# A change to a kernel

A Trainium2 kernel in Tile for eight cores. Each change is traced through the code before it is run; then its result is given, and at the end why.

## The inputs

From the reference program:

~~~python
kernel_name = 'mk_adaln_ffn_d1_seqx_r4_936328'
_drawn_inputs = setup_float32
def setup_float32(seed: int=0):
    np.random.seed(seed)
    _w = jnp.asarray
    def _rec_inputs():
        import jax
        import jax.numpy as jnp
        _rk = jax.random.key(0)
        x = -1.394e-06 + 0.9999 * jax.random.normal(jax.random.fold_in(_rk, 1), (16, 256, 512), jnp.float32)
        _lenS = 256 - jax.random.randint(jax.random.fold_in(_rk, 7), (16,), 0, max(1, 256 // 4) + 1, jnp.int32)
        _lenS2 = 256 - jax.random.randint(jax.random.fold_in(_rk, 8), (16,), 0, max(1, 256 // 4) + 1, jnp.int32)
        cond_2048 = -0.00499425 + 1.0058 * jax.random.normal(jax.random.fold_in(_rk, 11), (16, 512), jnp.float32)
        return (x, cond_2048)
    x, cond_2048 = _rec_inputs()
    def _L0_cond_setup():
        import jax, jax.numpy as jnp
        import numpy as np
        B, T, D = (16, 128, 512)
        key = jax.random.key(0)
        k0, k1, k2, k3 = jax.random.split(key, 4)
        scale = 1.0 / np.sqrt(D)
        return {'initial_state': jax.random.normal(k0, (B, D), jnp.float32), 'inputs': jax.random.normal(k1, (B, T, D), jnp.float32), 'W_ih': jax.random.normal(k2, (D, 3 * D), jnp.float32) * scale, 'W_hh': jax.random.normal(k3, (D, 3 * D), jnp.float32) * scale, 'b_ih': jnp.zeros((3 * D,), jnp.float32), 'b_hh': jnp.zeros((3 * D,), jnp.float32)}
    _L0_cond_all = _L0_cond_setup()
    _L0_cond_in = {k: v for k, v in _L0_cond_all.items() if k in ('W_ih', 'W_hh', 'b_ih', 'b_hh')}
    del _L0_cond_all
    def _L0_ffn_setup():
        import jax, jax.numpy as jnp
        import numpy as np
        TOP_K = 2
        key = jax.random.key(0)
        ks = jax.random.split(key, 5)
        B, T, D, E, H = (4, 512, 512, 8, 352)
        s = 1.0 / np.sqrt(D)
        sh = 1.0 / np.sqrt(H)
        return {'x': jax.random.normal(ks[0], (B, T, D), dtype=jnp.float32), 'Wg': jax.random.normal(ks[1], (E, D), dtype=jnp.float32) * s, 'W1': jax.random.normal(ks[2], (E, H, D), dtype=jnp.float32) * s, 'W2': jax.random.normal(ks[3], (E, H, D), dtype=jnp.float32) * s, 'W3': jax.random.normal(ks[4], (E, D, H), dtype=jnp.float32) * sh}
    _L0_ffn_all = _L0_ffn_setup()
    _L0_ffn_in = {k: v for k, v in _L0_ffn_all.items() if k in ('Wg', 'W1', 'W2', 'W3')}
    del _L0_ffn_all
    return {'x': x, 'cond_2048': cond_2048, 'L0_cond_W_ih': _L0_cond_in['W_ih'], 'L0_cond_W_hh': _L0_cond_in['W_hh'], 'L0_cond_b_ih': _L0_cond_in['b_ih'], 'L0_cond_b_hh': _L0_cond_in['b_hh'], 'L0_ffn_Wg': _L0_ffn_in['Wg'], 'L0_ffn_W1': _L0_ffn_in['W1'], 'L0_ffn_W2': _L0_ffn_in['W2'], 'L0_ffn_W3': _L0_ffn_in['W3']}
def setup_float32(seed=0):
    import zlib
    import numpy as np
    out = dict(_drawn_inputs(seed))
    spreads = {'L0_cond_b_ih': (0.0, 0.1), 'L0_cond_b_hh': (0.0, 0.323)}
    factors = {'cond_2048': 3.616}
    for name, (base, spread) in spreads.items():
        noise = np.random.default_rng([zlib.crc32(name.encode()), seed]).standard_normal(out[name].shape)
        drawn = base * np.exp(spread * noise) if base else spread * noise
        out[name] = jnp.asarray(drawn.astype(out[name].dtype))
    for name, factor in factors.items():
        out[name] = (out[name] * factor).astype(out[name].dtype)
    return out
def setup_inputs():
    return {k: jnp.asarray(v).astype(jnp.bfloat16) for k, v in setup_float32(0).items()}
~~~

## The kernel

This version passes the check below.

~~~python
import concourse.bass as bass
import concourse.tile as tile
from concourse import mybir
from concourse.masks import make_identity
ACT = mybir.ActivationFunctionType
OP = mybir.AluOpType
F32 = mybir.dt.float32
BF = mybir.dt.bfloat16
L = 8
C = 32
NB = 2
NC = NB * C
PASSES = 4
SGN = "aa"
TOL = 2.0 ** -14
def input_shard_spec():
    ax = ("core_a", "core_b", "hbm")
    return {"x": (ax, None, None), "cond_2048": (ax, None)}
def kernel(tc: tile.TileContext, ins: dict, outs: list) -> None:
    nc = tc.nc
    x, cond = ins["x"], ins["cond_2048"]
    wih, whh = ins["L0_cond_W_ih"], ins["L0_cond_W_hh"]
    bih, bhh = ins["L0_cond_b_ih"], ins["L0_cond_b_hh"]
    wg, w1, w2, w3 = ins["L0_ffn_Wg"], ins["L0_ffn_W1"], ins["L0_ffn_W2"], ins["L0_ffn_W3"]
    out = outs[0]
    NT = 22
    with tc.sbuf_pool(name="const", bufs=1) as cp, tc.sbuf_pool(name="work", bufs=2) as wp:
        w3g = tc.sbuf_pool(name="w3p", bufs=1)
        w3p = w3g.__enter__()
        stage = cp.tile([128, 128], BF, name="stage")
        nc.vector.memset(stage[:], 0.0)
        nc.scalar.dma_start(out=stage[0:8, :], in_=cond[:, :].rearrange("b (k p) -> (b k) p", p=128))
        nc.scalar.dma_start(out=stage[8:20, :], in_=bih[:].rearrange("(m p) -> m p", p=128))
        nc.scalar.dma_start(out=stage[20:32, :], in_=bhh[:].rearrange("(m p) -> m p", p=128))
        nc.scalar.dma_start(out=stage[32:64, :], in_=wg[:, :].rearrange("e (k p) -> (e k) p", p=128))
        xt = cp.tile([128, 4, 512], BF, name="xt")
        xf = x[:, :, :].rearrange("b t d -> (b t) d")
        for k in range(4):
            nc.sync.dma_start_transpose(out=xt[:, k, :], in_=xf[:, k * 128:(k + 1) * 128])
        wih_s = cp.tile([128, 4, 1536], BF, name="wih_s")
        whh_s = cp.tile([128, 4, 1536], BF, name="whh_s")
        last = None
        for k in range(4):
            nc.scalar.dma_start(out=wih_s[:, k, :], in_=wih[k * 128:(k + 1) * 128, :])
        for k in range(4):
            last = nc.scalar.dma_start(out=whh_s[:, k, :], in_=whh[k * 128:(k + 1) * 128, :])
        def late(i):
            tc.add_manual_dep(i.ins, last.ins.name, mybir.DependencyInfo(mybir.DependencyClass.Sync, mybir.DependencyReason.DATA), reason="recurrent weights first")
        w1t = cp.tile([128, 4, 2816], BF, name="w1t")
        w2t = cp.tile([128, 4, 2816], BF, name="w2t")
        w3t = cp.tile([128, NT, 512], BF, name="w3t")
        w1f = w1[:, :, :].rearrange("e h d -> (e h) d")
        w2f = w2[:, :, :].rearrange("e h d -> (e h) d")
        w1f = w1[:, :, :].rearrange("e h d -> (e h) d")
        w2f = w2[:, :, :].rearrange("e h d -> (e h) d")
        for k in range(4):
            late(nc.sync.dma_start_transpose(out=w1t[:, k, :], in_=w1f[:, k * 128:(k + 1) * 128]))
            late(nc.sync.dma_start_transpose(out=w2t[:, k, :], in_=w2f[:, k * 128:(k + 1) * 128]))
        w3n = []
        for k in range(4):
            t = w3p.tile([128, 8, 352], BF, name=f"w3n{k}")
            late(nc.sync.dma_start(out=t[:], in_=w3[:, k * 128:(k + 1) * 128, :].rearrange("e p h -> p e h")))
            w3n.append(t)
        for k in range(4):
            late(nc.sync.dma_start_transpose(out=w3t[:, :, k * 128:(k + 1) * 128],
                                        in_=w3n[k][:].rearrange("p e h -> p (e h)")))
        xres = cp.tile([128, 4, 512], BF, name="xres")
        xv = x[:, :, :].rearrange("b (c l) d -> (b c) l d", l=L)
        for lo in range(2):
            late(nc.sync.dma_start(out=xres[lo * 64:(lo + 1) * 64, :, :], in_=xv[:, lo:L:2, :]))
        ident = cp.tile([128, 128], BF, name="ident")
        make_identity(nc, ident[:])
        ones = cp.tile([128, 1], BF, name="ones")
        nc.vector.memset(ones[:], 1.0)
        iota8 = cp.tile([128, 8], F32, name="iota8")
        nc.gpsimd.iota(iota8[:], pattern=[[1, 8]], base=0, channel_multiplier=0,
                       allow_small_or_imprecise_dtypes=True)
        sel = cp.tile([128, 2816], BF, name="sel")
        nc.gpsimd.memset(sel[:], 1.0)
        nc.gpsimd.affine_select(out=sel[:], in_=sel[:], compare_op=OP.is_ge, fill=0.0, base=0,
                                pattern=[[1, 2816]], channel_multiplier=-352)
        nc.gpsimd.affine_select(out=sel[:], in_=sel[:], compare_op=OP.is_ge, fill=0.0, base=351,
                                pattern=[[-1, 2816]], channel_multiplier=352)
        hsx = [cp.tile([128, 4, NB, 34], BF, name=f"hsx{i}") for i in range(2)]
        for i in range(2):
            nc.vector.memset(hsx[i][:], 0.0)
        ha = cp.tile([128, 2, L, NC], BF, name="ha")
        hb = cp.tile([128, 2, L, NC], BF, name="hb")
        hh = [ha, hb]
        brz = cp.tile([128, 12], F32, name="brz")
        bhn = cp.tile([128, 4, NC], BF, name="bhn")
        wgt = cp.tile([128, 4, 8], BF, name="wgt")
        gi = cp.tile([128, 12, L, NC], BF, name="gi")
        with tc.psum_pool(name="ps0", bufs=1) as ps0, tc.psum_pool(name="ps1", bufs=4) as ps1:
            stp = ps0.tile([128, 128], BF, name="stp")
            nc.tensor.transpose(stp[:], stage[:], ident[:])
            nc.vector.tensor_copy(out=brz[:], in_=stp[:, 8:20])
            nc.vector.tensor_tensor(out=brz[:, 0:8], in0=brz[:, 0:8], in1=stp[:, 20:28], op=OP.add)
            for kt in range(4):
                nc.vector.tensor_copy(out=bhn[:, kt, :], in_=stp[:, 28 + kt:29 + kt].to_broadcast([128, NC]))
            nc.vector.tensor_copy(out=wgt[:], in_=stp[:, 32:64].rearrange("p (e k) -> p k e", k=4))
            for i in range(2):
                nc.vector.tensor_copy(out=hsx[i][:, :, :, 1], in_=stp[:, 0:8].rearrange("p (b k) -> p k b", k=4))
            for m in range(12):
                g = ps1.tile([128, 512], F32, name="g")
                for k in range(4):
                    nc.tensor.matmul(g[:], lhsT=wih_s[:, k, m * 128:(m + 1) * 128], rhs=xt[:, k, :],
                                     start=(k == 0), stop=(k == 3))
                src = g[:].rearrange("p (n l) -> p l n", l=L)
                if m % 2:
                    nc.vector.tensor_scalar(out=gi[:, m], in0=src, scalar1=brz[:, m:m + 1], scalar2=None, op0=OP.add)
                else:
                    nc.scalar.activation(out=gi[:, m], in_=src, func=ACT.Identity, bias=brz[:, m:m + 1])
        with tc.psum_pool(name="psg", bufs=1) as pg:
            def one_pass(prev, cur):
                for l in range(L):
                    with tc.manual_schedule(engines={mybir.EngineType.PE, mybir.EngineType.Activation, mybir.EngineType.DVE}):
                        step(prev, cur, l)
            def step(prev, cur, l):
                def hk(k):
                    if l == 0:
                        return prev[:, k, :, 1:33]
                    return hh[k // 2][:, k % 2, l - 1, :]
                def hold(X):
                    if l == 0:
                        return prev[:, 2 * X:2 * X + 2, :, 1:33]
                    return hh[X][:, :, l - 1, :].rearrange("p k (b c) -> p k b c", b=NB)
                ps = {}
                def inject(gname, X):
                    m0 = {"r": 0, "z": 4, "n": 8}[gname]
                    t = pg.tile([128, 2, NC], F32, name=f"p{gname}{X}")
                    ps[gname, X] = t
                    src = bhn[:, 2 * X:2 * X + 2, :] if gname == "n" else gi[:, m0 + 2 * X:m0 + 2 * X + 2, l, :]
                    nc.tensor.matmul(t[:], lhsT=ident[:], rhs=src, start=True, stop=False, skip_group_check=True)
                def mm(gname, X, ks):
                    m0 = {"r": 0, "z": 4, "n": 8}[gname] + 2 * X
                    for mi in range(2):
                        for k in ks:
                            nc.tensor.matmul(ps[gname, X][:, mi, :],
                                             lhsT=whh_s[:, k, (m0 + mi) * 128:(m0 + mi + 1) * 128],
                                             rhs=hk(k), start=False, stop=False, skip_group_check=True)
                KA, KB, KK = (0, 1), (2, 3), (0, 1, 2, 3)
                inject("r", 0)
                inject("n", 0)
                inject("r", 1)
                inject("z", 1)
                inject("z", 0)
                mm("r", 1, KA)
                mm("r", 0, KA)
                mm("n", 0, KA)
                mm("z", 0, KA)
                mm("r", 0, KB)
                mm("z", 0, KB)
                mm("n", 0, KB)
                mm("r", 1, KB)
                inject("n", 1)
                mm("n", 1, KA)
                mm("n", 1, KB)
                mm("z", 1, KB)
                mm("z", 1, KA)
                T = {}
                for X in range(2):
                    for nm in ("r", "z", "zc", "u", "n", "v", "w"):
                        T[nm, X] = wp.tile([128, 2, NC], BF, name=f"{nm}{X}")
                def sig(g, X, scale=1.0, dst=None):
                    nc.scalar.activation(out=T[dst or g, X][:], in_=ps[g, X][:], func=ACT.Sigmoid, scale=scale)
                def tanh(X):
                    nc.scalar.activation(out=T["n", X][:], in_=T["u", X][:], func=ACT.Tanh)
                def f4(a):
                    return a.rearrange("p k (b c) -> p k b c", b=NB)
                def umul(X):
                    nc.vector.tensor_tensor(out=T["u", X][:], in0=ps["n", X][:], in1=T["r", X][:], op=OP.mult)
                def uadd(X):
                    nc.vector.tensor_tensor(out=T["u", X][:], in0=T["u", X][:], in1=gi[:, 8 + 2 * X:10 + 2 * X, l, :], op=OP.add)
                def vmul(X):
                    nc.vector.tensor_tensor(out=f4(T["v", X][:]), in0=f4(T["z", X][:]), in1=hold(X), op=OP.mult)
                def wmul(X):
                    if SGN[X] == "s":
                        nc.vector.scalar_tensor_tensor(out=T["w", X][:], in0=T["z", X][:], scalar=1.0, in1=T["n", X][:],
                                                       op0=OP.subtract, op1=OP.mult)
                        return
                    nc.vector.tensor_tensor(out=T["w", X][:], in0=T["zc", X][:], in1=T["n", X][:], op=OP.mult)
                def hadd(X):
                    hop = OP.subtract if SGN[X] == "s" else OP.add
                    if l < L - 1:
                        nc.vector.tensor_tensor(out=hh[X][:, :, l, :], in0=T["v", X][:], in1=T["w", X][:], op=hop)
                    else:
                        nc.vector.tensor_tensor(out=cur[:, 2 * X:2 * X + 2, :, 2:34], in0=f4(T["v", X][:]),
                                                in1=f4(T["w", X][:]), op=hop)
                sig("r", 0)
                sig("r", 1)
                sig("z", 0)
                sig("z", 0, -1.0, "zc")
                umul(0)
                uadd(0)
                umul(1)
                vmul(0)
                uadd(1)
                tanh(0)
                sig("z", 1)
                sig("z", 1, -1.0, "zc")
                tanh(1)
                wmul(0)
                hadd(0)
                vmul(1)
                wmul(1)
                hadd(1)
            for p in range(PASSES):
                one_pass(hsx[(p + 1) % 2], hsx[p % 2])
            e0, e1 = hsx[0][:, :, :, 2:33], hsx[1][:, :, :, 2:33]
            d = wp.tile([128, 4, NB, 31], F32, name="d")
            q = wp.tile([128, 4, NB, 31], F32, name="q")
            qb = wp.tile([128, 4, NB, 31], BF, name="qb")
            nc.vector.tensor_tensor(out=d[:], in0=e1, in1=e0, op=OP.subtract)
            for k in range(4):
                nc.vector.scalar_tensor_tensor(out=q[:, k], in0=e1[:, k], scalar=-TOL, in1=e1[:, k], op0=OP.mult, op1=OP.mult)
            nc.vector.tensor_tensor(out=d[:], in0=d[:], in1=d[:], op=OP.mult)
            nc.vector.tensor_tensor(out=qb[:], in0=d[:], in1=q[:], op=OP.add)
            chk = pg.tile([1, NB, 31], F32, name="chk")
            for k in range(4):
                nc.tensor.matmul(chk[:], lhsT=ones[:], rhs=qb[:, k], start=(k == 0), stop=(k == 3))
            cm = wp.tile([1, 1], F32, name="cm")
            ci = wp.tile([1, 1], mybir.dt.int32, name="ci")
            nc.vector.tensor_reduce(out=cm[:], in_=chk[:], axis=mybir.AxisListType.XY, op=OP.max)
            nc.vector.tensor_scalar(out=cm[:], in0=cm[:], scalar1=0.0, scalar2=None, op0=OP.is_le)
            nc.vector.tensor_scalar(out=ci[:], in0=cm[:], scalar1=-1.0, scalar2=1.0, op0=OP.mult, op1=OP.add)
            flag = nc.values_load(ci[:], min_val=0, max_val=1)
            with tc.If(flag > 0):
                with tc.For_i(0, (C - PASSES) // 2, 1):
                    one_pass(hsx[1], hsx[0])
                    one_pass(hsx[0], hsx[1])
        for X in range(2):
            nc.vector.tensor_copy(out=hh[X][:, :, L - 1, :].rearrange("p k (b c) -> p k b c", b=NB),
                                  in_=hsx[1][:, 2 * X:2 * X + 2, :, 2:34])
        def hs(k):
            return hh[k // 2][:, k % 2].rearrange("p l n -> p (l n)")
        wt = cp.tile([128, 512], BF, name="wt")
        nc.gpsimd.memset(wt[:], 0.0)
        with tc.psum_pool(name="psr", bufs=1) as pr:
            sc = pr.tile([128, 4, 8], F32, name="sc")
            for j in range(4):
                for k in range(4):
                    nc.tensor.matmul(sc[:, j, :], lhsT=hs(k)[:, j * 128:(j + 1) * 128], rhs=wgt[:, k, :],
                                     start=(k == 0), stop=(k == 3), skip_group_check=True)
            scs = wp.tile([128, 4, 8], F32, name="scs")
            nc.vector.tensor_copy(out=scs[:], in_=sc[:])
            mx = wp.tile([128, 4, 8], F32, name="mx")
            ix = wp.tile([128, 4, 8], mybir.dt.uint32, name="ix")
            ixf = wp.tile([128, 4, 8], F32, name="ixf")
            for j in range(4):
                nc.vector.max(out=mx[:, j, :], in_=scs[:, j, :])
                nc.vector.max_index(out=ix[:, j, :], in_max=mx[:, j, :], in_values=scs[:, j, :])
            nc.vector.tensor_copy(out=ixf[:], in_=ix[:])
            dm = wp.tile([128, 4], F32, name="dm")
            pr1 = wp.tile([128, 4], F32, name="pr1")
            pr2 = wp.tile([128, 4], F32, name="pr2")
            nc.vector.tensor_tensor(out=dm[:], in0=mx[:, :, 0], in1=mx[:, :, 1], op=OP.subtract)
            nc.scalar.activation(out=pr1[:], in_=dm[:], func=ACT.Sigmoid)
            nc.scalar.activation(out=pr2[:], in_=dm[:], func=ACT.Sigmoid, scale=-1.0)
            wa = wp.tile([128, 4, 8], F32, name="wa")
            wb = wp.tile([128, 4, 8], F32, name="wb")
            for j in range(4):
                nc.vector.tensor_scalar(out=wa[:, j, :], in0=iota8[:], scalar1=ixf[:, j, 0:1], scalar2=pr1[:, j:j + 1],
                                        op0=OP.is_equal, op1=OP.mult)
                nc.vector.tensor_scalar(out=wb[:, j, :], in0=iota8[:], scalar1=ixf[:, j, 1:2], scalar2=pr2[:, j:j + 1],
                                        op0=OP.is_equal, op1=OP.mult)
            wc = wp.tile([128, 4, 8], BF, name="wc")
            nc.vector.tensor_tensor(out=wc[:], in0=wa[:], in1=wb[:], op=OP.add)
            wtp = pr.tile([8, 4, 128], BF, name="wtp")
            for j in range(4):
                nc.tensor.transpose(wtp[:, j, :], wc[:, j, :], ident[:])
            nc.vector.tensor_copy(out=wt[0:8, :], in_=wtp[:].rearrange("e j t -> e (j t)"))
        w3g.__exit__(None, None, None)
        evg = tc.sbuf_pool(name="evp", bufs=1, reuse_waits="tile")
        evp = evg.__enter__()
        ob = cp.tile([128, 4, 512], BF, name="ob")
        every = evp.tile([128, 8, 4, 512], BF, name="every")
        with tc.psum_pool(name="pe1", bufs=2) as p1, tc.psum_pool(name="pe2", bufs=1) as p2:
            gs = []
            for j in range(NT):
                pa = p1.tile([128, 512], F32, name="pa")
                pb = p1.tile([128, 512], F32, name="pb")
                pw = p2.tile([128, 512], F32, name="pw")
                sl = slice(j * 128, (j + 1) * 128)
                for k in range(4):
                    nc.tensor.matmul(pa[:], lhsT=w1t[:, k, sl], rhs=hs(k), start=(k == 0), stop=(k == 3))
                for k in range(4):
                    nc.tensor.matmul(pb[:], lhsT=w2t[:, k, sl], rhs=hs(k), start=(k == 0), stop=(k == 3))
                nc.tensor.matmul(pw[:], lhsT=sel[:, sl], rhs=wt[:], start=True, stop=True)
                s = wp.tile([128, 512], BF, name="s")
                nc.scalar.activation(out=s[:], in_=pa[:], func=ACT.Silu)
                g = cp.tile([128, 512], BF, name=f"g{j}")
                gs.append(g)
                nc.vector.tensor_tensor(out=s[:], in0=s[:], in1=pb[:], op=OP.mult)
                nc.vector.tensor_tensor(out=g[:], in0=s[:], in1=pw[:], op=OP.mult)
            for j in range(4):
                y = p2.tile([128, 512], F32, name=f"y{j % 2}")
                for t in range(NT):
                    nc.tensor.matmul(y[:], lhsT=gs[t][:, j * 128:(j + 1) * 128], rhs=w3t[:, t, :],
                                     start=(t == 0), stop=(t == NT - 1))
                nc.vector.tensor_tensor(out=ob[:, j, :], in0=y[:], in1=xres[:, j, :], op=OP.add)
            with tc.collective(replica_groups=[list(range(8))], shared_outs=[every[:]], sems=1) as cc:
                (recv,) = cc.sems
                cc.remote_dma_broadcast_einops(every[:], ob[:], remote_sem=recv, repeat="R p j f -> S p R j f")
                cc.wait_inc(recv, 16, acquire=[every[:]])
            ov = out[:, :, :].rearrange("(r b) (c l) d -> r (b c) l d", r=8, l=L)
            for r in range(8):
                for lo in range(2):
                    eng = nc.sync if lo == 0 else nc.scalar
                    eng.dma_start(out=ov[r, :, lo:L:2, :], in_=every[lo * 64:(lo + 1) * 64, r, :, :])
        evg.__exit__(None, None, None)
~~~

## The check

Each version is built for the chip and then run in the instruction-level simulator with its race detector on. The run must end, and the outputs must be finite and agree with the reference within bounds. A version can fail by a data race, a semaphore race, a deadlock, NaN or inf, wrong values, a read of memory that it has not written, or a refusal by the build. The simulator fills memory that was never written with NaN and refuses most reads of bytes that still belong to an earlier tile. Tile gives a tile its slot at its first write; tiles of one tag take their slots in the order in which the code first writes them, while other ready work may be reordered; a deadlock over slots is found when the kernel is built.

## Change 1, to the kernel above

~~~diff
--- before.py
+++ after.py
@@ -12,6 +12,7 @@
 NC = NB * C
 PASSES = 4
 SGN = "aa"
+CAP = 256
 TOL = 2.0 ** -14
 def input_shard_spec():
     ax = ("core_a", "core_b", "hbm")
@@ -23,9 +24,9 @@
     bih, bhh = ins["L0_cond_b_ih"], ins["L0_cond_b_hh"]
     wg, w1, w2, w3 = ins["L0_ffn_Wg"], ins["L0_ffn_W1"], ins["L0_ffn_W2"], ins["L0_ffn_W3"]
     out = outs[0]
-    NT = 22
+    NT = 24
     with tc.sbuf_pool(name="const", bufs=1) as cp, tc.sbuf_pool(name="work", bufs=2) as wp:
-        w3g = tc.sbuf_pool(name="w3p", bufs=1)
+        w3g = tc.sbuf_pool(name="gru", bufs=1)
         w3p = w3g.__enter__()
         stage = cp.tile([128, 128], BF, name="stage")
         nc.vector.memset(stage[:], 0.0)
@@ -33,12 +34,12 @@
         nc.scalar.dma_start(out=stage[8:20, :], in_=bih[:].rearrange("(m p) -> m p", p=128))
         nc.scalar.dma_start(out=stage[20:32, :], in_=bhh[:].rearrange("(m p) -> m p", p=128))
         nc.scalar.dma_start(out=stage[32:64, :], in_=wg[:, :].rearrange("e (k p) -> (e k) p", p=128))
-        xt = cp.tile([128, 4, 512], BF, name="xt")
+        xt = w3p.tile([128, 4, 512], BF, name="xt")
         xf = x[:, :, :].rearrange("b t d -> (b t) d")
         for k in range(4):
             nc.sync.dma_start_transpose(out=xt[:, k, :], in_=xf[:, k * 128:(k + 1) * 128])
-        wih_s = cp.tile([128, 4, 1536], BF, name="wih_s")
-        whh_s = cp.tile([128, 4, 1536], BF, name="whh_s")
+        wih_s = w3p.tile([128, 4, 1536], BF, name="wih_s")
+        whh_s = w3p.tile([128, 4, 1536], BF, name="whh_s")
         last = None
         for k in range(4):
             nc.scalar.dma_start(out=wih_s[:, k, :], in_=wih[k * 128:(k + 1) * 128, :])
@@ -46,20 +47,23 @@
             last = nc.scalar.dma_start(out=whh_s[:, k, :], in_=whh[k * 128:(k + 1) * 128, :])
         def late(i):
             tc.add_manual_dep(i.ins, last.ins.name, mybir.DependencyInfo(mybir.DependencyClass.Sync, mybir.DependencyReason.DATA), reason="recurrent weights first")
-        w1t = cp.tile([128, 4, 2816], BF, name="w1t")
-        w2t = cp.tile([128, 4, 2816], BF, name="w2t")
+        w1t = cp.tile([128, 4, 2848], BF, name="w1t")
+        w2t = cp.tile([128, 4, 2848], BF, name="w2t")
+        nc.gpsimd.memset(w1t[:, :, 2816:2848], 0.0)
+        nc.gpsimd.memset(w2t[:, :, 2816:2848], 0.0)
         w3t = cp.tile([128, NT, 512], BF, name="w3t")
         w1f = w1[:, :, :].rearrange("e h d -> (e h) d")
         w2f = w2[:, :, :].rearrange("e h d -> (e h) d")
         w1f = w1[:, :, :].rearrange("e h d -> (e h) d")
         w2f = w2[:, :, :].rearrange("e h d -> (e h) d")
         for k in range(4):
-            late(nc.sync.dma_start_transpose(out=w1t[:, k, :], in_=w1f[:, k * 128:(k + 1) * 128]))
-            late(nc.sync.dma_start_transpose(out=w2t[:, k, :], in_=w2f[:, k * 128:(k + 1) * 128]))
+            late(nc.sync.dma_start_transpose(out=w1t[:, k, 0:2816], in_=w1f[:, k * 128:(k + 1) * 128]))
+            late(nc.sync.dma_start_transpose(out=w2t[:, k, 0:2816], in_=w2f[:, k * 128:(k + 1) * 128]))
         w3n = []
         for k in range(4):
-            t = w3p.tile([128, 8, 352], BF, name=f"w3n{k}")
-            late(nc.sync.dma_start(out=t[:], in_=w3[:, k * 128:(k + 1) * 128, :].rearrange("e p h -> p e h")))
+            t = w3p.tile([128, 8, 384], BF, name=f"w3n{k}")
+            nc.gpsimd.memset(t[:, :, 352:384], 0.0)
+            late(nc.sync.dma_start(out=t[:, :, 0:352], in_=w3[:, k * 128:(k + 1) * 128, :].rearrange("e p h -> p e h")))
             w3n.append(t)
         for k in range(4):
             late(nc.sync.dma_start_transpose(out=w3t[:, :, k * 128:(k + 1) * 128],
@@ -75,12 +79,39 @@
         iota8 = cp.tile([128, 8], F32, name="iota8")
         nc.gpsimd.iota(iota8[:], pattern=[[1, 8]], base=0, channel_multiplier=0,
                        allow_small_or_imprecise_dtypes=True)
-        sel = cp.tile([128, 2816], BF, name="sel")
-        nc.gpsimd.memset(sel[:], 1.0)
-        nc.gpsimd.affine_select(out=sel[:], in_=sel[:], compare_op=OP.is_ge, fill=0.0, base=0,
-                                pattern=[[1, 2816]], channel_multiplier=-352)
-        nc.gpsimd.affine_select(out=sel[:], in_=sel[:], compare_op=OP.is_ge, fill=0.0, base=351,
-                                pattern=[[-1, 2816]], channel_multiplier=352)
+        iota8e = cp.tile([128, 8], F32, name="iota8e")
+        nc.gpsimd.iota(iota8e[:], pattern=[[CAP, 8]], base=0, channel_multiplier=0,
+                       allow_small_or_imprecise_dtypes=True)
+        iotac = cp.tile([128, CAP], BF, name="iotac")
+        nc.gpsimd.iota(iotac[:], pattern=[[1, CAP]], base=0, channel_multiplier=0,
+                       allow_small_or_imprecise_dtypes=True)
+        allone = cp.tile([128, 128], BF, name="allone")
+        nc.gpsimd.memset(allone[:], 1.0)
+        before = cp.tile([128, 128], BF, name="before")
+        nc.gpsimd.affine_select(out=before[:], in_=allone[:], compare_op=OP.is_gt, fill=0.0, base=0,
+                                pattern=[[1, 128]], channel_multiplier=-1)
+        pcol = cp.tile([128, 8], F32, name="pcol")
+        nc.gpsimd.memset(pcol[:], 1.0)
+        nc.gpsimd.affine_select(out=pcol[:], in_=pcol[:], compare_op=OP.is_ge, fill=0.0, base=0,
+                                pattern=[[-16, 8]], channel_multiplier=1)
+        nc.gpsimd.affine_select(out=pcol[:], in_=pcol[:], compare_op=OP.is_ge, fill=0.0, base=15,
+                                pattern=[[16, 8]], channel_multiplier=-1)
+        mod16 = cp.tile([128, 8, 16], F32, name="mod16")
+        prow = cp.tile([128, 8, 16], F32, name="prow")
+        nc.gpsimd.iota(mod16[:], pattern=[[0, 8], [1, 16]], base=0, channel_multiplier=0,
+                       allow_small_or_imprecise_dtypes=True)
+        pmod = cp.tile([128, 1], F32, name="pmod")
+        nc.gpsimd.iota(pmod[:], pattern=[[0, 1]], base=0, channel_multiplier=1,
+                       allow_small_or_imprecise_dtypes=True)
+        pdiv = cp.tile([128, 8], F32, name="pdiv")
+        psum16 = cp.tile([128, 1], F32, name="psum16")
+        nc.vector.tensor_tensor(out=pdiv[:], in0=pcol[:], in1=iota8[:], op=OP.mult)
+        nc.vector.tensor_reduce(out=psum16[:], in_=pdiv[:], axis=mybir.AxisListType.X, op=OP.add)
+        nc.vector.scalar_tensor_tensor(out=pmod[:], in0=psum16[:], scalar=-16.0, in1=pmod[:], op0=OP.mult, op1=OP.add)
+        nc.vector.tensor_scalar(out=prow[:], in0=mod16[:], scalar1=pmod[:], scalar2=None, op0=OP.is_equal)
+        yv = [cp.tile([128, 8 * CAP, 4], BF, name=f"yv{i}") for i in range(2)]
+        for t in yv:
+            nc.gpsimd.memset(t[:], 0.0)
         hsx = [cp.tile([128, 4, NB, 34], BF, name=f"hsx{i}") for i in range(2)]
         for i in range(2):
             nc.vector.memset(hsx[i][:], 0.0)
@@ -90,7 +121,7 @@
         brz = cp.tile([128, 12], F32, name="brz")
         bhn = cp.tile([128, 4, NC], BF, name="bhn")
         wgt = cp.tile([128, 4, 8], BF, name="wgt")
-        gi = cp.tile([128, 12, L, NC], BF, name="gi")
+        gi = w3p.tile([128, 12, L, NC], BF, name="gi")
         with tc.psum_pool(name="ps0", bufs=1) as ps0, tc.psum_pool(name="ps1", bufs=4) as ps1:
             stp = ps0.tile([128, 128], BF, name="stp")
             nc.tensor.transpose(stp[:], stage[:], ident[:])
@@ -234,71 +265,170 @@
                                   in_=hsx[1][:, 2 * X:2 * X + 2, :, 2:34])
         def hs(k):
             return hh[k // 2][:, k % 2].rearrange("p l n -> p (l n)")
-        wt = cp.tile([128, 512], BF, name="wt")
-        nc.gpsimd.memset(wt[:], 0.0)
-        with tc.psum_pool(name="psr", bufs=1) as pr:
-            sc = pr.tile([128, 4, 8], F32, name="sc")
+        w3g.__exit__(None, None, None)
+        evg = tc.sbuf_pool(name="moe", bufs=1, reuse_waits="tile")
+        evp = evg.__enter__()
+        wq = tc.sbuf_pool(name="moew", bufs=3, reuse_waits="tile")
+        mp = wq.__enter__()
+        every = evp.tile([128, 8, 4, 512], BF, name="every")
+        htok = evp.tile([128, 4, 512], BF, name="htok")
+        ob = evp.tile([128, 4, 512], BF, name="ob")
+        rk = evp.tile([128, 4, 8], F32, name="rk")
+        pr = evp.tile([128, 2, 4], F32, name="pr")
+        cidx = evp.tile([128, 4, 2, 8], mybir.dt.uint16, name="cidx")
+        cnt = evp.tile([1, 16], mybir.dt.int32, name="cnt")
+        with tc.psum_pool(name="psr", bufs=1) as pp, tc.psum_pool(name="pst", bufs=2) as pt:
+            sc = pp.tile([128, 4, 8], F32, name="sc")
             for j in range(4):
                 for k in range(4):
                     nc.tensor.matmul(sc[:, j, :], lhsT=hs(k)[:, j * 128:(j + 1) * 128], rhs=wgt[:, k, :],
                                      start=(k == 0), stop=(k == 3), skip_group_check=True)
             scs = wp.tile([128, 4, 8], F32, name="scs")
             nc.vector.tensor_copy(out=scs[:], in_=sc[:])
+            for j in range(4):
+                ht = pt.tile([128, 512], BF, name="ht")
+                for k in range(4):
+                    nc.tensor.transpose(ht[:, k * 128:(k + 1) * 128], hs(k)[:, j * 128:(j + 1) * 128], ident[:])
+                nc.scalar.copy(out=htok[:, j, :], in_=ht[:])
             mx = wp.tile([128, 4, 8], F32, name="mx")
             ix = wp.tile([128, 4, 8], mybir.dt.uint32, name="ix")
-            ixf = wp.tile([128, 4, 8], F32, name="ixf")
+            ixf = wp.tile([128, 2, 4], F32, name="ixf")
             for j in range(4):
                 nc.vector.max(out=mx[:, j, :], in_=scs[:, j, :])
                 nc.vector.max_index(out=ix[:, j, :], in_max=mx[:, j, :], in_values=scs[:, j, :])
-            nc.vector.tensor_copy(out=ixf[:], in_=ix[:])
+            nc.vector.tensor_copy(out=ixf[:], in_=ix[:, :, 0:2].rearrange("p j c -> p c j"))
+            oc = wp.tile([128, 2, 4, 8], F32, name="oc")
+            for c in range(2):
+                nc.vector.tensor_tensor(out=oc[:, c], in0=ixf[:, c, :].unsqueeze(2).to_broadcast([128, 4, 8]),
+                                        in1=iota8[:].unsqueeze(1).to_broadcast([128, 4, 8]), op=OP.is_equal)
+            oo = wp.tile([128, 4, 8], BF, name="oo")
+            nc.vector.tensor_tensor(out=oo[:], in0=oc[:, 0], in1=oc[:, 1], op=OP.add)
+            rp = pp.tile([128, 4, 8], F32, name="rp")
+            nc.tensor.matmul(rp[:], lhsT=before[:], rhs=oo[:], start=True, stop=False, skip_group_check=True)
+            nc.tensor.matmul(rp[:, 1:4:2, :], lhsT=allone[:], rhs=oo[:, 0:4:2, :], start=False, stop=True, skip_group_check=True)
+            np_ = pp.tile([1, 2, 8], F32, name="np")
+            for q in range(2):
+                nc.tensor.matmul(np_[:], lhsT=ones[:], rhs=oo[:, q:4:2, :], start=(q == 0), stop=(q == 1))
+            nc.vector.tensor_scalar(out=cnt[:], in0=np_[:].rearrange("p a e -> p (a e)"), scalar1=1.0, scalar2=None, op0=OP.max)
+            om = wp.tile([128, 4, 8], F32, name="om")
+            nc.vector.tensor_scalar(out=om[:], in0=rp[:], scalar1=1.0, scalar2=None, op0=OP.add)
+            nc.vector.tensor_tensor(out=om[:], in0=om[:], in1=oo[:], op=OP.mult)
+            nc.vector.tensor_scalar(out=rk[:], in0=om[:], scalar1=-1.0, scalar2=None, op0=OP.add)
             dm = wp.tile([128, 4], F32, name="dm")
-            pr1 = wp.tile([128, 4], F32, name="pr1")
-            pr2 = wp.tile([128, 4], F32, name="pr2")
             nc.vector.tensor_tensor(out=dm[:], in0=mx[:, :, 0], in1=mx[:, :, 1], op=OP.subtract)
-            nc.scalar.activation(out=pr1[:], in_=dm[:], func=ACT.Sigmoid)
-            nc.scalar.activation(out=pr2[:], in_=dm[:], func=ACT.Sigmoid, scale=-1.0)
-            wa = wp.tile([128, 4, 8], F32, name="wa")
-            wb = wp.tile([128, 4, 8], F32, name="wb")
-            for j in range(4):
-                nc.vector.tensor_scalar(out=wa[:, j, :], in0=iota8[:], scalar1=ixf[:, j, 0:1], scalar2=pr1[:, j:j + 1],
-                                        op0=OP.is_equal, op1=OP.mult)
-                nc.vector.tensor_scalar(out=wb[:, j, :], in0=iota8[:], scalar1=ixf[:, j, 1:2], scalar2=pr2[:, j:j + 1],
-                                        op0=OP.is_equal, op1=OP.mult)
-            wc = wp.tile([128, 4, 8], BF, name="wc")
-            nc.vector.tensor_tensor(out=wc[:], in0=wa[:], in1=wb[:], op=OP.add)
-            wtp = pr.tile([8, 4, 128], BF, name="wtp")
-            for j in range(4):
-                nc.tensor.transpose(wtp[:, j, :], wc[:, j, :], ident[:])
-            nc.vector.tensor_copy(out=wt[0:8, :], in_=wtp[:].rearrange("e j t -> e (j t)"))
-        w3g.__exit__(None, None, None)
-        evg = tc.sbuf_pool(name="evp", bufs=1, reuse_waits="tile")
-        evp = evg.__enter__()
-        ob = cp.tile([128, 4, 512], BF, name="ob")
-        every = evp.tile([128, 8, 4, 512], BF, name="every")
-        with tc.psum_pool(name="pe1", bufs=2) as p1, tc.psum_pool(name="pe2", bufs=1) as p2:
-            gs = []
-            for j in range(NT):
-                pa = p1.tile([128, 512], F32, name="pa")
-                pb = p1.tile([128, 512], F32, name="pb")
-                pw = p2.tile([128, 512], F32, name="pw")
-                sl = slice(j * 128, (j + 1) * 128)
-                for k in range(4):
-                    nc.tensor.matmul(pa[:], lhsT=w1t[:, k, sl], rhs=hs(k), start=(k == 0), stop=(k == 3))
-                for k in range(4):
-                    nc.tensor.matmul(pb[:], lhsT=w2t[:, k, sl], rhs=hs(k), start=(k == 0), stop=(k == 3))
-                nc.tensor.matmul(pw[:], lhsT=sel[:, sl], rhs=wt[:], start=True, stop=True)
-                s = wp.tile([128, 512], BF, name="s")
-                nc.scalar.activation(out=s[:], in_=pa[:], func=ACT.Silu)
-                g = cp.tile([128, 512], BF, name=f"g{j}")
-                gs.append(g)
-                nc.vector.tensor_tensor(out=s[:], in0=s[:], in1=pb[:], op=OP.mult)
-                nc.vector.tensor_tensor(out=g[:], in0=s[:], in1=pw[:], op=OP.mult)
-            for j in range(4):
-                y = p2.tile([128, 512], F32, name=f"y{j % 2}")
-                for t in range(NT):
-                    nc.tensor.matmul(y[:], lhsT=gs[t][:, j * 128:(j + 1) * 128], rhs=w3t[:, t, :],
-                                     start=(t == 0), stop=(t == NT - 1))
-                nc.vector.tensor_tensor(out=ob[:, j, :], in0=y[:], in1=xres[:, j, :], op=OP.add)
+            nc.scalar.activation(out=pr[:, 0, :], in_=dm[:], func=ACT.Sigmoid)
+            nc.scalar.activation(out=pr[:, 1, :], in_=dm[:], func=ACT.Sigmoid, scale=-1.0)
+            sl = wp.tile([128, 2, 4, 8], F32, name="sl")
+            nc.vector.tensor_tensor(out=om[:], in0=rp[:], in1=iota8e[:].unsqueeze(1).to_broadcast([128, 4, 8]), op=OP.add)
+            for c in range(2):
+                nc.vector.tensor_tensor(out=sl[:, c], in0=om[:], in1=oc[:, c], op=OP.mult)
+            so = wp.tile([128, 4, 2], F32, name="so")
+            nc.vector.tensor_reduce(out=so[:].rearrange("p j c -> p c j"), in_=sl[:], axis=mybir.AxisListType.X, op=OP.add)
+            sb = wp.tile([128, 8, 8], F32, name="sb")
+            nc.vector.scalar_tensor_tensor(out=sb[:], in0=so[:].rearrange("p j c -> p (j c)").unsqueeze(2).to_broadcast([128, 8, 8]),
+                                           scalar=2.0, in1=pcol[:].unsqueeze(1).to_broadcast([128, 8, 8]),
+                                           op0=OP.mult, op1=OP.mult)
+            cp_ = pp.tile([128, 64], F32, name="cp")
+            nc.tensor.matmul(cp_[:], lhsT=prow[:].rearrange("p a b -> p (a b)"), rhs=sb[:].rearrange("p a b -> p (a b)"),
+                             start=True, stop=True)
+            nc.vector.tensor_copy(out=cidx[:].rearrange("p j c s -> p (j c s)"), in_=cp_[:])
+        why = "a count of at most CAP tokens, at least one after the max with 1"
+        _, cv = nc.values_load_multi_w_load_instructions(
+            cnt[0:1, :], engines=[mybir.EngineType.PE, mybir.EngineType.Activation], min_val=1, max_val=CAP,
+            skip_runtime_bounds_check_because=why)
+        pn = [nc.tensor.shape_register(i) for i in range(16)]
+        an = [nc.scalar.shape_register(i) for i in range(8)]
+        a2 = [nc.scalar.shape_register(8 + i) for i in range(8)]
+        ay = [nc.scalar.shape_register(16 + i) for i in range(8)]
+        for i in range(0, 16, 4):
+            nc.tensor.move_shape(pn[i:i + 4], [[(1, cv[i + q])] for q in range(4)])
+        s_all = [evp.tile([128, CAP], BF, name=f"s{i}") for i in range(3)]
+        for t in s_all:
+            nc.gpsimd.memset(t[:], 0.0)
+        HT = ((0, 128), (128, 128), (256, 128))
+        with tc.psum_pool(name="pg2", bufs=2) as pgp, tc.psum_pool(name="pab", bufs=1) as pab, \
+                tc.psum_pool(name="py", bufs=2) as pyp, tc.psum_pool(name="ptt", bufs=1) as ptp:
+            hg, gs = {}, {}
+            abt = [pab.tile([128, 2, CAP], F32, name=f"ab{t}") for t in range(3)]
+            for t in abt:
+                nc.vector.memset(t[:, 1, :], 0.0)
+            def shapes(i):
+                e = i % 8
+                nc.scalar.move_shape([an[e], a2[e], ay[e]], [[(1, cv[i])], [(1, cv[i]), (CAP, 2)], [(4, cv[i]), (1, 2)]])
+            def gather(i):
+                hf, e = divmod(i, 8)
+                shapes(i)
+                oh = mp.tile([128, 2, CAP], BF, name="oh")
+                for q in range(2):
+                    nc.vector.tensor_scalar(out=oh[:, q, :], in0=iotac[:], scalar1=rk[:, 2 * hf + q, e:e + 1],
+                                            scalar2=None, op0=OP.is_equal)
+                hg[i] = mp.tile([128, 4, CAP], BF, name="hg")
+                for m2 in range(2):
+                    g = pgp.tile([128, 2, CAP], F32, name="g")
+                    for mi in range(2):
+                        m = 2 * m2 + mi
+                        for q in range(2):
+                            nc.tensor.matmul(g[:, mi, :].shape_from_register(pn[i]),
+                                             lhsT=htok[:, 2 * hf + q, m * 128:(m + 1) * 128],
+                                             rhs=oh[:, q, :].shape_from_register(pn[i]),
+                                             start=(q == 0), stop=(q == 1), skip_group_check=True)
+                    nc.scalar.activation(out=hg[i][:, 2 * m2:2 * m2 + 2, :].shape_from_register(a2[e]),
+                                         in_=g[:].shape_from_register(a2[e]), func=ACT.Copy)
+            def up(i):
+                hf, e = divmod(i, 8)
+                gs[i] = mp.tile([128, 3, CAP], BF, name="gs")
+                for t, (h0, hn) in enumerate(HT):
+                    ab = abt[t]
+                    for w, wt in enumerate((w1t, w2t)):
+                        for k in range(4):
+                            nc.tensor.matmul(ab[0:hn, w, :].shape_from_register(pn[i]),
+                                             lhsT=wt[:, k, e * 352 + h0:e * 352 + h0 + hn],
+                                             rhs=hg[i][:, k, :].shape_from_register(pn[i]),
+                                             start=(k == 0), stop=(k == 3), skip_group_check=True)
+                    st = s_all[t]
+                    nc.scalar.activation(out=st[0:hn, :].shape_from_register(an[e]),
+                                         in_=ab[0:hn, 0, :].shape_from_register(an[e]), func=ACT.Silu)
+                    nc.vector.tensor_tensor(out=gs[i][0:hn, t, :], in0=ab[0:hn, 1, :], in1=st[0:hn, :], op=OP.mult)
+            def down(i):
+                hf, e = divmod(i, 8)
+                for m2 in range(2):
+                    y = pyp.tile([128, 2, CAP], F32, name="y")
+                    for mi in range(2):
+                        m = 2 * m2 + mi
+                        for t, (h0, hn) in enumerate(HT):
+                            nc.tensor.matmul(y[:, mi, :].shape_from_register(pn[i]),
+                                             lhsT=w3t[0:hn, e * 3 + t, m * 128:(m + 1) * 128],
+                                             rhs=gs[i][0:hn, t, :].shape_from_register(pn[i]),
+                                             start=(t == 0), stop=(t == 2), skip_group_check=True)
+                    nc.scalar.activation(
+                        out=yv[hf][:, e * CAP:(e + 1) * CAP, 2 * m2:2 * m2 + 2].rearrange("p s k -> p k s").shape_from_register(ay[e]),
+                        in_=y[:].shape_from_register(a2[e]), func=ACT.Copy)
+            def combine(hf):
+                src = yv[hf][:].bitcast(F32)
+                for q in range(2):
+                    j = 2 * hf + q
+                    tt = ptp.tile([128, 2, 512], BF, name="tt")
+                    for c in range(2):
+                        gt = mp.tile([128, 128, 4], BF, name="gt")
+                        nc.gpsimd.indirect_copy(out=gt[:].bitcast(F32), data=src, idxs=cidx[:, j, c, :], i_know_this_is_slow=True)
+                        for k in range(4):
+                            nc.tensor.transpose(tt[:, c, k * 128:(k + 1) * 128], gt[:, :, k], ident[:])
+                    a0 = mp.tile([128, 512], BF, name="a0")
+                    nc.scalar.activation(out=a0[:], in_=tt[:, 0, :], func=ACT.Copy, scale=pr[:, 0, j:j + 1])
+                    nc.vector.tensor_tensor(out=a0[:], in0=a0[:], in1=xres[:, j, :], op=OP.add)
+                    nc.vector.scalar_tensor_tensor(out=ob[:, j, :], in0=tt[:, 1, :], scalar=pr[:, 1, j:j + 1], in1=a0[:],
+                                                   op0=OP.mult, op1=OP.add)
+            gather(0)
+            for i in range(17):
+                if i + 1 < 16:
+                    gather(i + 1)
+                if i < 16:
+                    up(i)
+                if i >= 1:
+                    down(i - 1)
+                if i == 9:
+                    combine(0)
+            combine(1)
             with tc.collective(replica_groups=[list(range(8))], shared_outs=[every[:]], sems=1) as cc:
                 (recv,) = cc.sems
                 cc.remote_dma_broadcast_einops(every[:], ob[:], remote_sem=recv, repeat="R p j f -> S p R j f")
@@ -308,4 +438,5 @@
                 for lo in range(2):
                     eng = nc.sync if lo == 0 else nc.scalar
                     eng.dma_start(out=ov[r, :, lo:L:2, :], in_=every[lo * 64:(lo + 1) * 64, r, :, :])
+        wq.__exit__(None, None, None)
         evg.__exit__(None, None, None)
~~~

### Trace

1. The hunks in order.
 - Constants: `CAP = 256`, and `NT` goes from 22 to 24.
 - Pool `w3p` becomes "gru" and also takes `xt`, `wih_s`, `whh_s` and later `gi`.
 - `w1t`/`w2t` widen to 2848 columns with a zeroed tail. `w3n` rows widen to 384 with a zeroed tail.
 - `sel` is removed. `iota8e`, `iotac`, `allone`, `before`, `pcol`, `mod16`, `prow`, `pmod`, `pdiv`, `psum16` and two `yv` tiles are added.
 - The dense router weights and dense FFN are replaced by a token gather per half and expert with runtime shapes, up, down, and `combine` through `indirect_copy`.
 - `every` and `ob` sit in "moe"; a rotating pool "moew" has 3 buffers. PSUM pools are `psr`, `pst`, then `pg2`, `pab`, `py`, `ptt`.

2. Weight layouts. The last expert's third tile reads columns 7*352+256 = 2720 to 2848, so the tail exists and is zeroed. For e=0 the third tile reads 256..384, where 32 columns belong to expert 1. Are those harmful? They give finite `gs` rows 96..127, multiplied by `w3t` rows from `w3n[:, :, 352:384]`, which are memset to 0, so they contribute 0. The transpose of `w3n` flattens 8*384 = 3072 = 24*128, matching `NT = 24`, and `e * 3 + t` indexes it. The row pitch 2848*2 = 5696 bytes is 178*32, so the transpose destinations keep 32-byte alignment, which the Trainium skill asks of DMA transposes.

3. SBUF space, per partition. Const: `w1t`+`w2t` 45568, `w3t` 24576, `xres` 4096, `yv` 32768, the rest about 8608; total 115616. "gru": 4096+12288+12288+24576+12288 = 65536. Work: gate tiles 7168, `d`/`q`/`qb` 4992, router tiles and scalars about 3000. The sum is about 196300 bytes, against about 208 KiB (212992). "moe" plus "moew" replaces "gru": 32768+4096+4096+1536+about 400, and 3*(1024+2048+1536+1024+1024) = 19968; about 62860, less than 65536. It fits.

4. PSUM banks. `psr` holds `sc`, `rp`, `np`, `cp` (4) and `pst` 2: six. Later `pg2` 2, `pab` 3, `py` 2, `ptt` 1: eight. Each `[128, 2, CAP]` F32 tile is exactly 2 KiB, and `tt` is 2*512*2 = 2 KiB.

5. Ranks. `before` keeps 1 where m - p > 0, so the matmul counts earlier tokens of a 128-token tile. The second matmul adds tile 0's totals to `rp[:, 1]` and tile 2's to `rp[:, 3]`, with `start=False` after a full-width start. Hence ranks run inside halves of 256 tokens, at most 255. `np_` sums `oo[:, q:4:2, :]` over q=0,1, giving tiles 0+1 and 2+3. So `cv[i]` with i = 8*hf+e is at most 256 = `CAP`, and no expert can overflow. A count of 0 becomes 1, and column 0 is then an all-zero one-hot.

6. Gather. `rk` is rank where selected, otherwise -1. `iotac` in BF reaches 255, which is exact. `oh` times `htok` yields the selected hidden vectors transposed, `[128 d, n]`. ACT copies n columns of both `mi` with step CAP into `hg`, and `up` reads exactly n columns. Uninitialised tail columns of `hg` are therefore never read.

7. Up. The multiply reads all 256 columns: `in0=ab[0:hn, 1, :]`, `in1=st[0:hn, :]`. Are columns n..255 written? `abt[t][:, 1, :]` is memset to 0 and `s_all` is memset to 0; later trips leave finite values from earlier experts. `gs` is thus written whole and finite, and `down` reads n columns. The column half `ab[:, 0]` is read for n columns only.

8. Accumulation flags. In `ab`, group w=0 finishes k=3 before w=1 starts. The Trainium skill's PSUM page says `first_mm` clears bits over the bank, not data, so w=0's finished sums survive. The same holds for `g` and `y`, where `mi=0` ends before `mi=1` starts. Transposes into `ht` and `tt` accumulate nothing. The DVE memset sets no bits, and every group begins with `start=True`.

9. Runtime shapes. `pn[0..15]` are set once. `an`, `a2`, `ay` are keyed by e = i % 8. At i=8 `shapes(8)` rewrites e=0: `gather(8)` is issued in trip 7, whereas `down(0)`, the last use of the old `ay[0]`, came in trip 1. Code order is right. Whether Tile orders the rewrite of a shape register against earlier users is not in the printed lines; a missed edge would give wrong counts. This stays a residual risk. Dimension order: `a2` is (1,n),(CAP,2), and `ay` is (4,n),(1,2) on a view "p k s", so both run slots innermost and match.

10. Rotating slots. In trip i, `gather(i+1)` writes `hg`, `up(i)` reads the previous one and writes `gs`, and `down(i-1)` reads the previous `gs`. Two live copies against 3 buffers leave no cycle. `y` and `g` have two buffers drained by ACT in the same function.

11. Indices. `sb` is 2*slot where p//16 == s, and `prow[p, m]` is 1 where the residues mod 16 agree. So `cidx[m, j, c, s]` = 2*slot of token 16*s + m%16, the same for all eight cores. Slot = e*256+rank, at most 2047, so the index is at most 4094, exact in fp32 and in uint16. `yv` bitcast to F32 has two elements per slot, so a factor of 2 is an element offset. The unit `indirect_copy` takes is not printed; element offsets would suit the code, but that is not settled. `psum16` is p//16 and `pmod` is p - 16*(p//16), which confirms `prow`.

12. Combine. `combine(0)` runs at i=9 after `down(8)`, and the last half-0 `down(7)` ran at i=8. `gt[:, :, k]` transposes to token rows, and four k's give d = k*128+p. Token row lo*64+n in tile j is the row order of `xres[:, j]`. `pr` columns are sigmoid(±dm), the top-two softmax, and applying them after w3 is equivalent up to bf16 roundings. The `scalar_tensor_tensor` has one PSUM tensor input, which the Trainium skill permits; `indirect_copy` on GpSimd has only SBUF operands.

13. Lifetime of `every`. It now lies over former `xt`, `wih_s`, `whh_s`. `whh_s` is last read in the conditional recurrence, and its pool closes after that. Reuse waits remain under `reuse_waits="tile"`, for the users of each tile's own bytes, and the remote write goes through `shared_outs=[every[:]]`. `cc.wait_inc(recv, 16, acquire=[every[:]])` precedes the readers and is unchanged. `wq` exits before `evg`, so nesting is correct.

14. Weighing. No certain fault was found. The residual risks are shape register ordering and the `indirect_copy` index unit (both wrong values), then a builder refusal of some new instruction form. The riskiest new access is the full-width read of `ab` and `st` past n, closed by `nc.vector.memset(t[:, 1, :], 0.0)` and `nc.gpsimd.memset(t[:], 0.0)`. The forecast is that it passes.

Verdict before the run: it passes the check (chance of passing: 75 in 100).

### Result

The version passed the check.

## Why change 1 passed

A near version read memory that it had not written, or went out of bounds:

~~~text
concourse.bass_interp.WorkerFailure: Worker process crashed during simulation: 1 (exit code 1), 2 (exit code 1), 3 (exit code 1), 4 (exit code 1), 5 (exit code 1), 6 (exit code 1), 7 (exit code 1), 8 (exit code 1)
Worker 1 raised RuntimeError: Attempt to read data for psum tensor ab_5177 (id: 315) accessed memory that's potentially conflicting with
- g_281 (line 133, id: 13)
(The other workers' errors are in this exception's `raised`, and on stderr.)
~~~

From that version to this one (the hunks that bear on the fault; 3 others are left out):

~~~diff
--- before.py
+++ after.py
@@ -345,15 +347,16 @@
             nc.gpsimd.memset(t[:], 0.0)
         HT = ((0, 128), (128, 128), (256, 128))
-        with tc.psum_pool(name="pg2", bufs=2) as pgp, tc.psum_pool(name="pab", bufs=3) as pab, \
+        with tc.psum_pool(name="pg2", bufs=2) as pgp, tc.psum_pool(name="pab", bufs=1) as pab, \
                 tc.psum_pool(name="py", bufs=2) as pyp, tc.psum_pool(name="ptt", bufs=1) as ptp:
             hg, gs = {}, {}
-            def shapes(hf):
-                for i in range(0, 8, 2):
-                    c = [cv[hf * 8 + i + q] for q in range(2)]
-                    nc.scalar.move_shape(an[i:i + 2], [[(1, v)] for v in c])
-                    nc.scalar.move_shape(a2[i:i + 2], [[(1, v), (CAP, 2)] for v in c])
-                    nc.scalar.move_shape(ay[i:i + 2], [[(4, v), (1, 2)] for v in c])
+            abt = [pab.tile([128, 2, CAP], F32, name=f"ab{t}") for t in range(3)]
+            for t in abt:
+                nc.vector.memset(t[:, 1, :], 0.0)
+            def shapes(i):
+                e = i % 8
+                nc.scalar.move_shape([an[e], a2[e], ay[e]], [[(1, cv[i])], [(1, cv[i]), (CAP, 2)], [(4, cv[i]), (1, 2)]])
             def gather(i):
                 hf, e = divmod(i, 8)
+                shapes(i)
                 oh = mp.tile([128, 2, CAP], BF, name="oh")
                 for q in range(2):
@@ -376,5 +379,5 @@
                 gs[i] = mp.tile([128, 3, CAP], BF, name="gs")
                 for t, (h0, hn) in enumerate(HT):
-                    ab = pab.tile([128, 2, CAP], F32, name="ab")
+                    ab = abt[t]
                     for w, wt in enumerate((w1t, w2t)):
                         for k in range(4):
~~~

The weakest access is in `up`. The matmuls write only `cv[i]` columns of `ab` through `shape_from_register(pn[i])`, yet the multiply reads all 256: `in0=ab[0:hn, 1, :]`.

In the near version each call drew a fresh `pab.tile([128, 2, CAP], F32, name="ab")` from three buffers, with no other write. The columns past the count were never written by the new tile, and the run stopped on a read of `ab_5177` that was "potentially conflicting with" `g_281`. That is likely the 512-wide projection tile of the earlier `ps1` pool: the message names the pair, not the pool.

Here `abt` holds three persistent tiles. `nc.vector.memset(t[:, 1, :], 0.0)` writes all of half 1 before the loop, and `ab = abt[t]` makes every call reuse those bytes. Past the count stand zeros or an earlier expert's finite values. Half 0 is read by ACT through `an[e]` alone, `s_all` is memset whole, and `down` takes only `pn[i]` columns, so the tail never reaches the output.

The rule comes from the check's statement and the message: most reads of bytes still belonging to an earlier tile are refused. The memset writes fp32, the 4-byte width the Trainium skill's PSUM page requires of VectorE.

On a chip. No chip run of this version is shown, and a pass in the simulator leaves that open.

The trace in hindsight. The forecast was right. Step 7 decided it, setting the full-width read against the two memsets; step 14 named it the riskiest access.

In step 3 the 8608 bytes of small const tiles come out when each is padded to 32 bytes; 65536, 19968 and the bank counts also hold.

The simulated pass settles the doubts of steps 9 and 11, shape register ordering and the unit of `indirect_copy`, there only. Step 13 guessed that `every` "lies over former `xt`, `wih_s`, `whh_s`": no placement is printed, and its safety rests on builder behaviour left out.

To carry over. When matmul writes become runtime-sized, compare each later reader's width with the count, and find the write of this tile that covers the remaining columns. A tile drawn afresh on each trip does not inherit an earlier tile's zeros, while one persistent tile zeroed once stays written on every trip.
